# A change to a kernel

A Trainium2 kernel in raw Bass. Each change is traced through the code before it is run; then its result is given, and at the end why.

## The inputs

From the reference program:

~~~python
kernel_name = 'mk_gnn_ffn_d1_gnn_r8_32d505'
~~~

The reference program's inputs, by name, type and shape:

~~~text
x: float32 [6250, 256]
src: int32 [200000]
dst: int32 [200000]
edge_type_16: int32 [200000]
edge_weight1: float32 [200000, 1]
L0_gnn_weight: float32 [8, 256, 256]
L0_gnn_w_comp: float32 [16, 8]
L0_gnn_h_bias: float32 [256]
L0_gnn_loop_weight: float32 [256, 256]
L0_ffn_gate_w: float32 [256, 16]
L0_ffn_gate_b: float32 [16]
L0_ffn_w1: float32 [16, 256, 512]
L0_ffn_b1: float32 [16, 512]
L0_ffn_w2: float32 [16, 512, 256]
L0_ffn_b2: float32 [16, 256]
L0_ffn_gamma: float32 [256]
L0_ffn_beta: float32 [256]
~~~

## The kernel

This version passes the check below. Parts that the changes do not touch are left out, as marked.

~~~python
import numpy as np
import concourse.bass as bass
from concourse import mybir
from concourse.alu_op_type import AluOpType as ALU
F32 = mybir.dt.float32
BF16 = mybir.dt.bfloat16
I32 = mybir.dt.int32
ACT = mybir.ActivationFunctionType
AX = mybir.AxisListType
P = 128
N, H = 6250, 256
E = 200000
R, B = 16, 8
X, F, K = 16, 512, 2
EPS = 1e-5
HC, FC = H // P, F // P
WIN = 16
# ... lines 18 to 23 left out
NT2 = -(-NW // TW)
# ... lines 25 to 29 left out
NT = 2 * NT2
LANES = P // R
NBLK = 1568
# ... lines 33 to 45 left out
SC = -(-STEPS // CS) * CS
# ... lines 47 to 50 left out
assert sum(n for _, n, _ in CHUNK) == TURNS - FIRST and all(n % NS == 0 for _, n, _ in CHUNK) and FIRST % NS == 0
# ... lines 52 to 65 left out
CTL = 20
assert U <= 2 * NB - 1 and NWP % 2 == 0 and TW % 4 == 0 and WL % 4 == 0
RB = 56
GB = 14
ROWS = 8
AHEAD = 4
IB = 2 * (RB // GB)
EG = 2
CTL_PART = (84, 72, 64, 60)
assert NBLK % RB == 0 and RB % GB == 0 and RB % ROWS == 0 and AHEAD < ROWS and sum(CTL_PART) == TURNS and all(n % NS == 0 for n in CTL_PART)
assert all(t + n <= 8 * i <= TURNS for t, n, i in CHUNK)
# ... lines 77 to 83 stand in the diff
assert SLOTS % SB == 0 and SB % XS == 0 and SB % 2 == 0
def at_least_one(e, loaded, held):
    for to, of in zip(held, loaded):
        e.reg_alu(to, of, 1, ALU.max)
    return held
def clear_semaphores(nc):
# ... lines 90 to 110 left out
        self.eng, self.sem, self.base, self.n = eng, sem, 0, 0
    def add(self, ins):
        self.n += 1
        return ins.then_inc(self.sem, 1)
# ... lines 115 to 121 left out
def turns(e, n, body, ch=None):
# ... lines 123 to 131 left out
        ch.base, ch.n = base + n0 + i * per, 0
        body(i)
        assert ch.n == per
    ch.base, ch.n = base, n0 + n * per
def later(i):
    return not isinstance(i, int) or i > 0
# ... lines 138 to 149 left out
        self.ctl = dram("ctl_rows", (TURNS * CTL,), I32)
        self.pairs = dram("pair_rows", (TURNS,), I32)
# ... lines 152 to 156 left out
class EdgeBlocks:
    TYP, DST, WGT = range(3)
# ... lines 159 to 175 left out
XQ = [(q * 5, min(q * 5 + 5, NT2 - 1)) for q in range(5)]
def row_stats(e, xt, st, s_st, t0, t1):
    for t in range(t0, t1):
        for m in range(2):
            e.bn_stats(st[:, 2 * t + m, :], xt[:, t, m * H:(m + 1) * H]).then_inc(s_st, 1)
def edges_in(nc, d, x, src, dst, typ, wgt, unsorted, xt, s_x):
    from contextlib import ExitStack
    ctx = ExitStack()
    with ctx:
        def sb(name, shape, dt=F32):
            return ctx.enter_context(nc.sbuf_tensor(name, shape, dt))
        def sem(name):
            return ctx.enter_context(nc.semaphore(name))
# ... lines 189 to 191 left out
        st, mv = sb("st", [P, NT, 6]), sb("mv", [P, NT, 2])
        var, rstd, half, nmr = (sb(n, [P, NT]) for n in ("var", "rstd", "half", "nmr_x"))
        half_i = sb("half_i", [P, NT], I32)
        psF = ctx.enter_context(nc.psum_tensor("psF", [P, BANK], F32))
        s_pad, s_cp, s_in, s_d, s_rose, s_sum, s_xz = (sem(n) for n in ("pads", "copied", "dst_in", "dve", "rose", "summed", "x_zero"))
        s_st, s_nm = sem("x_stats"), sem("nmr")
# ... lines 198 to 201 left out
        def _(e):
# ... lines 203 to 215 left out
            e.wait_ge(s_st, NT)
# ... lines 217 to 226 left out
            e.tensor_scalar(nmr[:, :], nmr[:, :], -1.0, None, ALU.mult).then_inc(s_nm, 1)
# ... lines 228 to 235 left out
            e.wait_ge(s_sum, 1)
# ... lines 237 to 241 left out
        def _(e):
            e.wait_ge(s_rose, 1)
            e.matmul(psF[0:1, 0:1], rose[:, :], ones[:, :], start=True, stop=True).then_inc(s_sum, 1)
# ... lines 245 to 273 left out
def sort_edges(nc, d, src, dst, typ, wgt, unsorted, s_sent):
    from contextlib import ExitStack
    ctx = ExitStack()
    with ctx:
        def sb(name, shape, dt=F32):
            return ctx.enter_context(nc.sbuf_tensor(name, shape, dt))
        def sem(name):
            return ctx.enter_context(nc.semaphore(name))
        D = len(s_sent)
# ... lines 283 to 301 left out
        s_in, s_c, s_d, s_cnt, s_sum = sem("in"), sem("const"), sem("dve"), sem("counted"), sem("summed")
# ... lines 303 to 309 left out
        def _(e):
            with if_unsorted(e):
                for c, a in enumerate((src, dst, typ)):
                    e.dma_start(ids[:, c, :], a.rearrange("(p n) -> p n", p=EC)).then_inc(s_in, 16)
                e.dma_start(wf[:, :], wgt.rearrange("(p n) -> p n", p=EC)).then_inc(s_in, 16)
# ... lines 315 to 328 left out
        def _(e):
            with if_unsorted(e):
                e.iota(win_no[:, :], [[1, NW]], base=0, channel_multiplier=0, allow_small_or_imprecise_dtypes=True).then_inc(s_c, 1)
                e.iota(tri_i[:, :], [[1, EC]], base=0, channel_multiplier=-1, allow_small_or_imprecise_dtypes=True).then_inc(s_c, 1)
                with e.Fori(0, EL // D) as i:
                    for k in range(D):
                        e.wait_ge(s_rd, D * i + k + 1)
                        e.sem_inc(s_p, 1)
                        e.indirect_dma_start(d.rec, bass.IndirectOffsetOnAxis(ap=to[k][:, 0:1], axis=0), row[k][:, :], None).then_inc(s_sent[k], 16)
        @blk.tensor
        def _(e):
            with if_unsorted(e):
                e.wait_ge(s_cnt, 1)
                e.matmul(psC[0:EC, 0:NW], ones[:, :], place[:, :], start=True, stop=True)
                e.matmul(psB[0:EC, 0:NW], tri[:, :], place[:, :], start=True, stop=True).then_inc(s_sum, 1)
        @blk.vector
        def _(e):
            with if_unsorted(e):
# ... lines 347 to 363 left out
                e.wait_ge(s_sum, 1)
# ... lines 365 to 381 left out
                def columns(i):
                    for k in range(D):
# ... lines 384 to 386 left out
                        e.tensor_copy(row[k][:, :], rec[:, bass.ds(D * i + k, 1), :].rearrange("p i c -> p (i c)")).then_inc(s_rd, 1)
# ... lines 388 to 392 left out
def steps(nc, d, ident, tables, room, pairs, jcol, wcol, spread, srcT, xt, s_feat, w_comp, wcd, halfs, win_n):
    from contextlib import ExitStack
    ctx = ExitStack()
    with ctx:
        def sb(name, shape, dt=F32):
            return ctx.enter_context(nc.sbuf_tensor(name, shape, dt))
        def sem(name):
            return ctx.enter_context(nc.semaphore(name))
# ... lines 401 to 422 left out
        ps = [pb(f"psS{i}") for i in range(4)]
        psJ = pb("psJ")
        psR = [pb(f"psR{i}") for i in range(2)]
        s_sti, s_room, s_first = sem("start_i"), sem("room"), sem("first")
        s_c, s_d, s_st, s_sg, s_cnt, s_j, s_jc = (sem(n) for n in ("const", "dve", "started", "signed", "counted", "jrow", "jcol"))
# ... lines 428 to 432 left out
        def _(e):
# ... lines 434 to 445 left out
            with nc.allow_non_contiguous_dma("a word of every GB-th block"):
                e.dma_start(room[0:1, RB // GB - 1:RB // GB - 1 + NBLK // GB].unsqueeze(2), d.starts.rearrange("(o m g) -> o m g", o=1, g=GB)[:, :, 0:1]).then_inc(s_room, 16)
# ... lines 448 to 460 left out
        def _(e):
            def signs(k):
# ... lines 463 to 465 left out
                e.activation(signed[k % 2][:, :], step_no[0:EP, :], ACT.Sign, bias=start_n[:, i:i + 1]).then_inc(s_sg, 1)
# ... lines 467 to 471 left out
            e.activation(src_f[:, :], src[:, :], ACT.Copy, bias=float(N - 1), scale=-1.0).then_inc(s_srcf, 1)
            for k in range(2, len(SIGNED)):
                signs(k)
            for q in range(4):
                n = min(4, EB - 4 * q)
                e.wait_ge(s_col, q + 1)
                e.copy(srcT[:, :].rearrange("n (p i) -> n i p", i=EB)[:, 4 * q:4 * q + n, :], psR[q % 2][:, 0:n * EP].rearrange("n (i p) -> n i p", i=n)).then_inc(s_colr, 1)
        @blk.vector
        def _(e):
# ... lines 481 to 485 left out
            e.memset(room[:, :], 1).then_inc(s_sti, 1)
# ... lines 487 to 494 left out
            for k, i in enumerate(plain):
                if k >= 2:
                    e.wait_ge(s_cnt, plain[k - 2] + 1)
                e.tensor_scalar(started[k % 2][:, :], step_no[0:EP, :], start[:, i:i + 1], None, ALU.is_ge).then_inc(s_st, 1)
# ... lines 499 to 511 left out
        def _(e):
            e.wait_ge(s_d, 3)
            def started_sum(i):
# ... lines 515 to 518 left out
                else:
                    k = plain.index(i)
                    e.wait_ge(s_st, k + 1)
# ... lines 522 to 543 left out
def expand(nc, d, wcd, halfs, win_n, ident, tables, wend, pairs, jcol, wcol, spread, dstS, wgtS, coefS, s_got, s_feat, srcT, rows, s_row):
    from contextlib import ExitStack
    ctx = ExitStack()
    with ctx:
        def sb(name, shape, dt=F32):
            return ctx.enter_context(nc.sbuf_tensor(name, shape, dt))
        def sem(name):
            return ctx.enter_context(nc.semaphore(name))
        def pb(name):
            return [ctx.enter_context(nc.psum_tensor(f"{name}{i}", [P, BANK], F32)) for i in range(2)]
        GR = 8
        edge = [sb(f"edge{g}", [P, 3, P], I32) for g in range(GR)]
        typ, dst = ([edge[g][:, k, :] for g in range(GR)] for k in (EdgeBlocks.TYP, EdgeBlocks.DST))
        wgt = [edge[g][:, EdgeBlocks.WGT, :].bitcast(F32) for g in range(GR)]
# ... lines 558 to 583 left out
        s_js, s_cz, s_ctl = sem("js"), sem("ctl_ready"), sem("ctl")
# ... lines 585 to 595 left out
        def _(e):
# ... lines 597 to 599 left out
            def ahead(j):
                if j >= AHEAD:
                    e.wait_ge(s_row[(j - AHEAD) % ROWS], 16 * ((j - AHEAD) // ROWS + 1))
                e.indirect_dma_start(rows[:, j * H:(j + 1) * H], None, d.feat, bass.IndirectOffsetOnAxis(ap=srcT[:, j:j + 1], axis=0)).then_inc(s_row[j % ROWS], 16)
            for g in range(SG):
# ... lines 605 to 610 left out
                e.indirect_dma_start(edge[g % GR][:, :, :].rearrange("p k n -> p (k n)"), None, d.edges.rearrange("j k n -> j (k n)"),
                                     bass.IndirectOffsetOnAxis(ap=jcol[:, g:g + 1], axis=0)).then_inc(s_got[g % GR], 16)
# ... lines 613 to 620 left out
        def _(e):
# ... lines 622 to 625 left out
            e.dma_start(d.ctl.rearrange("(p n) -> p n", p=CP), rows_c[:, :, :].rearrange("p t c -> p (t c)")).then_inc(s_ctl, 16)
            e.dma_start(d.pairs.rearrange("(p n) -> p n", p=CP), rows_p[:, :, :].rearrange("p t c -> p (t c)")).then_inc(s_ctl, 16)
            e.wait_ge(s_ctl, 32)
            for q, n in enumerate(CTL_PART):
                t0 = sum(CTL_PART[0:q])
                e.dma_start(tables[32 * q:32 * q + 1, 0:n * CTL], d.ctl[t0 * CTL:(t0 + n) * CTL].rearrange("(o n) -> o n", o=1)).then_inc(s_ctl, 16)
            e.dma_start(pairs[:, 2:TURNS // 2 + 2, :].rearrange("o t c -> o (t c)"), d.pairs.rearrange("(o n) -> o n", o=1)).then_inc(s_ctl, 16)
            def coefs_out(n):
                e.wait_ge(s_co, n + 1)
                if n < NEAR:
                    e.dma_start(d.coef[:, 0:(NEAR * CS - LATE) * B], coefS[:, LATE * B:NEAR * CS * B]).then_inc(s_near, 16)
# ... lines 637 to 648 left out
        def _(e):
# ... lines 650 to 654 left out
            def group(g):
# ... lines 656 to 658 left out
                e.copy(wgtS[:, g * P:g * P + n], psT[g % 2][:, P:P + n]).then_inc(s_tc, 1)
# ... lines 660 to 665 left out
            for n in range(total):
# ... lines 667 to 672 left out
                if OP0 <= n < OP0 + EB:
# ... lines 674 to 678 left out
                    e.activation(opened[i % 2][:, :], win_no[0:EP, :], ACT.Sign, bias=win_n[:, i:i + 1]).then_inc(s_op, 1)
        @blk.tensor
        def _(e):
            def group(g):
# ... lines 683 to 687 left out
                e.transpose(psT[g % 2][:, P:2 * P], wgt[g % GR][:, :], ident[:, :]).then_inc(s_tp, 1)
# ... lines 689 to 718 left out
        def _(e):
# ... lines 720 to 795 left out
            ch(e.scalar_tensor_tensor(wend[:, 0:NWP // 2 - 1], second(win_no), float(EP * EB // 2), second(psN), ALU.add, ALU.add))
            ends = wend[:, 0:NWP // 2 - 1]
            ch(whole_turns(e, ch, ends, ends, ends))
            ch(e.memset(wend[:, NWP // 2 - 1:WPAD // 2], TURNS))
def moments(e, ch, st, mv, n):
    ch(e.tensor_tensor(mv[:, :, 0], st[:, :, 1], st[:, :, 4], ALU.add))
    ch(e.tensor_scalar(mv[:, :, 0], mv[:, :, 0], 0.5, None, ALU.mult))
    ch(e.tensor_tensor(mv[:, :, 1], st[:, :, 1], st[:, :, 4], ALU.subtract))
    ch(e.tensor_tensor(mv[:, :, 1], mv[:, :, 1], mv[:, :, 1], ALU.mult))
    ch(e.tensor_scalar(mv[:, :, 1], mv[:, :, 1], 0.25, None, ALU.mult))
    ch(e.tensor_tensor(st[:, :, 2], st[:, :, 2], st[:, :, 5], ALU.add))
    ch(e.scalar_tensor_tensor(mv[:, :, 1], st[:, :, 2], 1.0 / n, mv[:, :, 1], ALU.mult, ALU.add))
def identity(nc, ident, ident_i):
    with nc.semaphore("id_i") as s_i, nc.Block() as blk:
        @blk.gpsimd
        def _(e):
            e.iota(ident_i[:, :], [[1, P]], base=0, channel_multiplier=-1, allow_small_or_imprecise_dtypes=True).then_inc(s_i, 1)
        @blk.vector
# ... lines 814 to 820 stand in the diff
        def sb(name, shape, dt=F32):
            return ctx.enter_context(nc.sbuf_tensor(name, shape, dt))
        def sem(name):
            return ctx.enter_context(nc.semaphore(name))
        zero = sb("zero", [P, H])
        S = [sb(f"S{h}", [P, U * ZC]) for h in range(NS)]
# ... lines 827 to 835 left out
        mv = small[:, 12:16].rearrange("p (m k) -> p m k", m=2)
# ... lines 837 to 849 left out
        s_ft, s_xr, s_tile, s_gr, s_y, s_st = sem("ft_in"), sem("xr_in"), sem("tile_done"), sem("tile_read"), sem("y_done"), sem("rows_st")
# ... lines 851 to 855 left out
        def _(e):
            for c in range(HC):
                e.dma_start(wb[:, c, :, :], a["L0_gnn_weight"].rearrange("b (c p) o -> c p b o", p=P)[c, :, :, :]).then_inc(s_w, 16)
            e.dma_start(lw[:, :, :], a["L0_gnn_loop_weight"].rearrange("(c p) o -> p c o", p=P)).then_inc(s_w, 16)
            e.dma_start(hb[:, :], a["L0_gnn_h_bias"].partition_broadcast(P)).then_inc(s_w, 16)
            e.dma_start(choice[0][:, :], a["L0_ffn_gate_b"].partition_broadcast(P)).then_inc(s_gb, 16)
            e.dma_start(gw[:, :, :], a["L0_ffn_gate_w"].rearrange("(c p) e -> p c e", p=P)).then_inc(s_w, 16)
            def rows_in(i):
                for j in range(RB):
                    e.wait_ge(s_row[j % ROWS], i * (RB // ROWS * 16) + (j // ROWS + 1) * 16)
                    e.sem_inc(s_in, 1)
            i0 = 0
            for k, (t, n, i1) in enumerate(CHUNK):
# ... lines 869 to 872 left out
                e.dma_start(coefS[:, c], d.coef[:, c]).then_inc(s_late[k], 16)
# ... lines 874 to 877 left out
        def _(e):
            regs, room_held = ([e.alloc_register(f"{n}{q}") for q in range(IB)] for n in ("room", "room_held"))
            e.iota(choice[1][:, :], [[1, X]], base=-X, channel_multiplier=0, allow_small_or_imprecise_dtypes=True).then_inc(s_xno, 1)
            e.iota(node.rearrange("p (m n) -> p m n", m=2), [[1, 2], [2, WIN // 2]], base=0, channel_multiplier=0, allow_small_or_imprecise_dtypes=True).then_inc(s_node, 1)
            def blocks(group):
                if group % IB == 0 or group == EG:
                    i = group // IB
                    e.load(regs, room[0:1, i * IB:(i + 1) * IB])
# ... lines 886 to 889 left out
                for j in range(group * GB, (group + 1) * GB):
                    e.wait_ge(s_in, j - AHEAD + 1)
                    e.indirect_dma_start(rows[:, j % RB * H:(j % RB + 1) * H], None, d.feat, bass.IndirectOffsetOnAxis(ap=srcT[:, j:j + 1], axis=0)).then_inc(s_row[j % ROWS], 16)
            for group in range(EG, NBLK // GB):
                blocks(group)
        @blk.vector
# ... lines 896 to 914 stand in the diff
                e.wait_ge(s_st, 32 * tile1)
                ch(e.tensor_tensor(y[0:Q, :, :], psG[0:Q, :].rearrange("p (m f) -> p m f", m=2), hb[0:Q, :].unsqueeze(1).to_broadcast([Q, 2, H]), ALU.add))
                e.sem_inc(s_gr, 1)
                e.wait_ge(s_xr, 16 * tile1)
                ch(e.scalar_tensor_tensor(h[0:Q, :, :].rearrange(flat), y[0:Q, :, :].rearrange(flat), 0.0, h[0:Q, :, :].rearrange(flat), ALU.max, ALU.add))
                for m in range(2):
                    ch.add(e.bn_stats(st[0:Q, m, :], h[0:Q, m, :]))
                ch.wait()
                e.sem_inc(s_wt, 1)
# ... lines 924 to 930 stand in the diff
                ch(e.tensor_scalar(r.bitcast(I32), ri[0:Q, :], -1.0, float(0x5f3759df), ALU.mult, ALU.add))
                for _ in range(3):
                    ch(e.tensor_tensor(t, v, r, ALU.mult))
                    ch(e.tensor_tensor(t, t, r, ALU.mult))
# ... lines 935 to 941 stand in the diff
            regs, look_held = [e.alloc_register(f"look{k}") for k in range(2)], [e.alloc_register("look_held")]
            def look(i):
                e.load(regs, pairs[0:1, bass.ds(i, 1), :])
                with e.If(e.snap(regs[0], min_val=0, max_val=1)):
                    nodes(e.snap(at_least_one(e, regs[1:2], look_held)[0], min_val=1, max_val=NT2), P)
            def pair(i, t0, c0, h0):
# ... lines 948 to 950 left out
                e.tensor_tensor(both, dstS[:, bass.ds(turn * U, 2 * U)].unsqueeze(2).to_broadcast([P, 2 * U, WIN]),
                                node_h.unsqueeze(1).to_broadcast([P, 2 * U, WIN]), ALU.is_equal).then_inc(s_hot, 1)
                e.wait_ge(s_hot, turn + 1)
                e.tensor_tensor(both, both, wgtS[:, bass.ds(turn * U, 2 * U)].unsqueeze(2).to_broadcast([P, 2 * U, WIN]), ALU.mult).then_inc(s_hot, 1)
                for h in range(2):
# ... lines 956 to 959 left out
                    e.tensor_tensor(S[h0 + h][:, :].rearrange("p (s b n) -> p s b n", s=U, b=B), both[:, h * U:(h + 1) * U, :].unsqueeze(2).to_broadcast([P, U, B, WIN]),
                                    coefS[:, bass.ds((i * NS + (c0 + h0 + h)) * U * B, U * B)].rearrange("p (s b) -> p s b", b=B).unsqueeze(3).to_broadcast([P, U, B, WIN]),
# ... lines 962 to 986 left out
        def _(e):
# ... lines 988 to 995 left out
            def y_columns(base, n, turn, Q):
                e.wait_ge(s_y, turn)
# ... lines 998 to 1010 left out
            def f_columns(tile1, Q):
                e.wait_ge(s_ft, tile1 * 16)
                e.wait_ge(s_gr, tile1)
# ... lines 1014 to 1018 left out
            def tile_product(tile1, nw):
                e.wait_ge(s_w, 16 * (HC + 3))
                e.wait_ge(s_z, tile1 * (TW // 2) if nw == TW else (tile1 - 1) * (TW // 2) + nw // 2)
# ... lines 1022 to 1029 left out
                Q = nw * WIN // 2
# ... lines 1031 to 1045 left out
                e.wait_ge(s_fev, tile1)
# ... lines 1047 to 1079 left out
        def _(e):
            e.wait_ge(s_zr, 1)
            def features_in(t, Q):
                e.dma_start(fts[0:Q, :], d.feat[bass.ds(t * GN2, 2 * Q), :].rearrange("(p m) f -> p (m f)", m=2)).then_inc(s_ft, 16)
            def rows_in(t, nw):
                if nw == TW:
                    e.dma_start(h[:, :, :], a["x"][bass.ds(t * GN2, GN2), :].rearrange("(p m) f -> p m f", m=2)).then_inc(s_xr, 16)
                else:
                    e.dma_start(h[0:TAIL, :, :], a["x"][t * GN2:N, :].rearrange("(p m) f -> p m f", m=2)).then_inc(s_xr, 16)
            def rows_out(t, Q):
                for to, of in ((d.y[1:NPAD + 1, :], y), (d.h, h)):
                    e.dma_start(to[bass.ds(t * GN2, 2 * Q), :].rearrange("(p m) f -> p m f", m=2), of[0:Q, :, :]).then_inc(s_st, 16)
# ... lines 1092 to 1094 left out
            def columns_out(to, of, Q, done):
                if Q == P:
                    e.copy(to[:, :], of[:, :]).then_inc(done, 1)
                else:
                    e.copy(to[:, :].rearrange("p (c q) -> p c q", q=P)[:, :, 0:Q], of[:, :].rearrange("p (c q) -> p c q", q=P)[:, :, 0:Q]).then_inc(done, 1)
            def logits_out(base, n, t, Q):
                of = filled(base, n)
                e.copy(logit[0:Q, bass.ds(2 * t, 2), :].rearrange("p m e -> p (m e)"), of[0:Q, 0:2 * X]).then_inc(s_ev, 1)
            features_in(0, P)
            rows_in(0, TW)
            for to in (d.y, d.two):
                e.dma_start(to[0:1, :], zero[0:1, :]).then_inc(s_st, 16)
            regs, ends = ([e.alloc_register(f"{n}{k}") for k in range(TW // 2)] for n in ("end", "end_held"))
            def tiles(t, nw):
# ... lines 1109 to 1122 left out
                if later(t):
                    e.wait_ge(s_y, t + 1)
# ... lines 1125 to 1135 left out
                if later(t):
                    e.wait_ge(s_st, 32 * (t + 1))
# ... lines 1138 to 1143 left out
            e.wait_ge(s_y, NT2 + 1)
# ... lines 1145 to 1148 left out
            e.wait_ge(s_st, 32 * (NT2 + 1))
EARLY = NT - 6
def chosen(e, ch, logits, choice, work, t0, t1):
    gb, xno, best, hot, both = choice
    logit, tmp, pick = work
# ... lines 1154 to 1173 left out
def route(nc, choice, ident, w1, w2, logits, w1s, w2s, s_win, wgt, slot_x, at_rows):
    from contextlib import ExitStack
    ctx = ExitStack()
    with ctx:
        def sb(name, shape, dt=F32):
            return ctx.enter_context(nc.sbuf_tensor(name, shape, dt))
        def sem(name):
            return ctx.enter_context(nc.semaphore(name))
        gb, xno, best, hot, both = choice
        logit = sb("logit_b", [P, NT - EARLY, X])
        few = sb("few", [P, NT - EARLY, X])
        diff = sb("diff", [P, NT])
        sd = sb("sd2", [P, NT])
# ... lines 1187 to 1190 left out
        part = sb("part", [P, 1])
# ... lines 1192 to 1207 left out
        lo, hi, row = (sb(n, [P, NT, K]) for n in ("pos_lo", "pos_hi", "row_no"))
        GT = 5
        in_lane = [sb(f"in_lane{k}", [P, GT * K, P]) for k in range(2)]
        D = 4
# ... lines 1212 to 1224 left out
        Q = [(0, X // 2), (X // 2, X)]
# ... lines 1226 to 1244 left out
        def _(e):
            e.iota(lane[:, :], [[1, P]], base=0, channel_multiplier=0, allow_small_or_imprecise_dtypes=True).then_inc(s_c, 1)
            e.iota(part[:, :], [[0, 1]], base=0, channel_multiplier=1, allow_small_or_imprecise_dtypes=True).then_inc(s_c, 1)
# ... lines 1248 to 1251 left out
        def _(e):
# ... lines 1253 to 1260 left out
            e.matmul(psX[0:1, 0:P], sx[:, 0:1], ident[:, :], start=True, stop=True).then_inc(s_sxt, 1)
# ... lines 1262 to 1270 left out
        def _(e):
            e.wait_ge(s_df, 1)
            e.activation(sd[:, :], diff[:, :], ACT.Exp).then_inc(s_e, 1)
            e.wait_ge(s_hi, 1)
            for j in range(NT * K):
# ... lines 1276 to 1281 left out
                e.activation(off[n % 2][:, :], tile_no[:, :], ACT.Abs, bias=hi_n[:, t, k:k + 1]).then_inc(s_off, 1)
# ... lines 1283 to 1285 left out
                e.activation(tile_of(j), off[n % 2][:, :], ACT.Relu, bias=row[:, t, k:k + 1], scale=-32768.0).then_inc(s_tileA, 1)
        @blk.vector
        def _(e):
# ... lines 1289 to 1345 left out
            for j in range(NT * K):
# ... lines 1347 to 1357 left out
                e.tensor_scalar(tile_of(j), tile_no[:, :], hi[:, t, k:k + 1], row[:, t, k:k + 1], ALU.is_equal, ALU.mult).then_inc(s_tile, 1)
# ... lines 1359 to 1368 left out
def experts(nc, d, b1, b2, w1s, w2s, s_win, ident, slot_x, at_rows, s_in, s_out, kept):
    from contextlib import ExitStack
    ctx = ExitStack()
    with ctx:
        def sb(name, shape, dt=F32):
            return ctx.enter_context(nc.sbuf_tensor(name, shape, dt))
        def sem(name):
            return ctx.enter_context(nc.semaphore(name))
        def pb(name):
            return ctx.enter_context(nc.psum_tensor(name, [P, BANK], F32))
        b1r = sb("b1_rows", [X * FC, P])
        b1T = sb("b1T", [P, X * FC])
        b2b = sb("b2_b", [P, X * H])
        xs = [sb(f"xs{k}", [P, H]) for k in range(XS)]
        xT = [sb(f"xT{k}", [P, H]) for k in range(2)]
# ... lines 1384 to 1394 stand in the diff
        def _(e):
            e.dma_start(b1r[:, :], b1.rearrange("e (c p) -> (e c) p", p=P)).then_inc(s_b, 16)
            e.dma_start(b2b[:, :], b2.rearrange("e f -> (e f)").partition_broadcast(P)).then_inc(s_b2, 16)
            for s in s_win:
                e.wait_ge(s, 16 * (HC + FC))
                e.sem_inc(s_wx, 1)
            for t in range(HK):
                e.dma_start(kept[:, t, :], d.h[t * GN2:(t + 1) * GN2, :].rearrange("(p m) f -> p (m f)", m=2)).then_inc(s_kept, 16)
            e.wait_ge(s_kept, 16 * HK)
        def load_experts(e, at, n):
            e.load(n, slot_x[0:1, bass.ds(at, len(n))])
            return [e.snap(r, min_val=0, max_val=X - 1) for r in n]
        @blk.gpsimd
# ... lines 1408 to 1414 stand in the diff
                e.indirect_dma_start(d.two, bass.IndirectOffsetOnAxis(ap=at_rows[:, n + 4, 1:2], axis=0), os_[n % 2][:, :], None).then_inc(s_out[n % 2], 16)
            for n in range(XS + 2):
                fetch(n)
            for n in range(SLOTS):
                if n + XS + 2 < SLOTS + 2:
                    fetch(n + XS + 2)
# ... lines 1421 to 1423 left out
            for k in range(XS):
                e.wait_ge(s_in[k], 16 * len(range(k, SLOTS + 2, XS)))
        @blk.scalar
        def _(e):
            regs = [e.alloc_register(f"ax{k}") for k in range(SB)]
            e.wait_ge(s_b1, 1)
            def relu(n, k, wait, ex):
                e.wait_ge(s_h, n + 1)
                if wait:
                    e.wait_ge(s_o, n - 1)
                for c in range(FC):
                    last = e.activation(hT[k][:, c * P:(c + 1) * P], psH[k][:, c * P:(c + 1) * P], ACT.Relu, bias=b1T[:, bass.ds(ex * FC + c, 1)])
                last.then_inc(s_hc, 1)
            relu(0, 0, False, load_experts(e, 0, regs[0:1])[0])
            def slots(i):
                ex = load_experts(e, SB * i + 1, regs)
                for k in range(SB):
                    relu(SB * i + k + 1, (k + 1) % 2, later(i) or k >= 1, ex[k])
            turns(e, SLOTS // SB, slots)
        @blk.tensor
        def _(e):
            def x_tp(n, k, q, turn, wait):
                e.wait_ge(s_in[q], 16 * (turn + 1))
                if wait:
                    e.wait_ge(s_xc, n - 1)
                for c in range(HC):
                    last = e.transpose(psX[k][:, c * P:(c + 1) * P], xs[q][:, c * P:(c + 1) * P], ident[:, :])
                last.then_inc(s_xt, 1)
            def h_mm(n, k, wait):
                e.wait_ge(s_xc, n + 1)
                e.wait_ge(s_w1, n + 1)
                if wait:
                    e.wait_ge(s_hc, n - 1)
# ... lines 1457 to 1460 left out
                last.then_inc(s_h, 1)
            def o_mm(n, k, wait, ex):
                e.wait_ge(s_hc, n + 1)
                if wait:
                    e.wait_ge(s_oc, n - 1)
                for c in range(FC):
                    last = e.matmul(psO[k][:, 0:H], hT[k][:, c * P:(c + 1) * P], w2s[:, bass.ds(ex, 1), c, :].rearrange("p e f -> p (e f)"), start=(c == 0), stop=(c == FC - 1))
                last.then_inc(s_o, 1)
            regs = [e.alloc_register(f"ex{k}") for k in range(SB)]
            e.wait_ge(s_b, 16)
            e.transpose(psB[:, 0:X * FC], b1r[:, :], ident[0:X * FC, 0:X * FC]).then_inc(s_bt, 1)
            x_tp(0, 0, 0, 0, False)
            x_tp(1, 1, 1, 0, False)
            h_mm(0, 0, False)
            def slots(i):
                ex = load_experts(e, SB * i, regs)
                for k in range(SB):
                    n = SB * i + k
                    x_tp(n + 2, k % 2, (k + 2) % XS, SB // XS * i + (k + 2) // XS, True)
                    h_mm(n + 1, (k + 1) % 2, later(i) or k >= 1)
                    o_mm(n, k % 2, later(i) or k >= 2, ex[k])
            turns(e, SLOTS // SB, slots)
        @blk.vector
        def _(e):
            regs, part_held = [e.alloc_register(f"gx{k}") for k in range(SB + 2)], e.alloc_register("part_held")
            e.wait_ge(s_bt, 1)
            e.tensor_copy(b1T[:, :], psB[:, 0:X * FC]).then_inc(s_b1, 1)
            def copy_x(n, k, wait):
                e.wait_ge(s_xt, n + 1)
                if wait:
                    e.wait_ge(s_h, n - 1)
                e.tensor_copy(xT[k][:, :], psX[k][:, 0:H]).then_inc(s_xc, 1)
            def copy_w1(k, ex):
# ... lines 1494 to 1516 stand in the diff
        D = 5
        LAG = 2
        def sb(name, shape, dt=F32):
            return ctx.enter_context(nc.sbuf_tensor(name, shape, dt))
# ... lines 1521 to 1529 stand in the diff
        st = [sb(f"st3{k}", [P, 2, 6]) for k in range(D)]
        mv = [sb(f"mv3{k}", [P, 2, 2]) for k in range(D)]
# ... lines 1532 to 1539 stand in the diff
        def part(m):
            return slice(m * H, (m + 1) * H)
        def rows_of(t):
            return kept[:, t, :] if t < HK else hi[t % D][:, :]
        def rows_here(e, t):
            if t >= HK:
                e.wait_ge(s_hi[t % D], 16 * len(range(t % D + -(-(HK - t % D) // D) * D, t + 1, D)))
        def nodes_of(t):
            return TAIL if t == NT2 - 1 else P
        def pairs_of(rows, t, n):
            return rows[t * GN2:t * GN2 + 2 * n, :].rearrange("(p m) f -> p (m f)", m=2)
        @blk.sync
        def _(e):
            def load(t):
                k, n = t % D, nodes_of(t)
                if t >= HK:
                    e.dma_start(hi[k][0:n, :], pairs_of(d.h, t, n)).then_inc(s_hi[k], 16)
                e.dma_start(g[k][0:n, :], pairs_of(two, t, n)).then_inc(s_g[k], 16)
            for t in range(D):
                load(t)
# ... lines 1560 to 1574 stand in the diff
                for m in M:
# ... lines 1576 to 1595 stand in the diff
            for t in range(NT2):
                k = t % D
                if t >= D:
# ... lines 1599 to 1609 stand in the diff
            e.wait_ge(s_w, 32)
            def with_beta(t):
                k = t % D
# ... lines 1613 to 1637 stand in the diff
                for m in M:
                    last = e.bn_stats(st[k][:, m, :], ps[k][:, part(m)])
# ... lines 1640 to 1667 stand in the diff
                    stats(t)
                if t >= LAG:
                    scaled(t - LAG)
# ... lines 1671 to 1678 stand in the diff
        def sb(name, shape, dt=F32):
            return ctx.enter_context(nc.sbuf_tensor(name, shape, dt))
        def far(name, shape, dt=F32):
            return pre.enter_context(nc.sbuf_tensor(name, shape, dt, side="right"))
        def sem(name):
            return ctx.enter_context(nc.semaphore(name))
        words = [n * CTL for n in CTL_PART]
        own = [0, WPAD // 2, (RB + NBLK) // GB, TURNS + 4]
        tables = sb("tables", [97, max(n + k for n, k in zip(words, own))], I32)
        srcT = sb("srcT", [P, NBLK], I32)
        rows = sb("rows", [P, RB * H])
        dstS = sb("dstS", [P, SC], BF16)
        wgtS = sb("wgtS", [P, SC])
        s_x, s_feat, s_w = [sem(f"xt_in{q}") for q in range(len(XQ) + 1)], sem("feat_st"), sem("weights")
        ctl = [tables[32 * q:32 * q + 1, 0:n].rearrange("o (t c) -> o t c", c=CTL) for q, n in enumerate(words)]
        wend, room, pairs = (tables[32 * q:32 * q + 1, words[q]:words[q] + own[q]] for q in range(1, 4))
        pairs = pairs.rearrange("o (t c) -> o t c", c=2)
        with pre:
            xt = rows[:, 0:NT2 * 2 * H].rearrange("p (t f) -> p t f", t=NT2)
            wcd, halfs, win_n = far("wcd", [P, LANES * B]), far("halfs", [EP, P], BF16), far("win_neg", [EP, EB])
            jcol, wcol, spread = far("jcol", [P, SG], I32), far("wcol", [P, SG]), far("spread", [P, P * R], BF16)
            edges = (a["src"], a["dst"], a["edge_type_16"], a["edge_weight1"].rearrange("n o -> (n o)"))
            with nc.sbuf_tensor("unsorted", [1, 1], I32) as unsorted:
                edges_in(nc, d, a["x"], *edges, unsorted, xt, s_x)
                sort_edges(nc, d, *edges, unsorted, sent)
            steps(nc, d, ident, tables, room, pairs, jcol, wcol, spread, srcT, xt, s_feat, a["L0_gnn_w_comp"], wcd, halfs, win_n)
# ... lines 1705 to 1711 stand in the diff
    d = Scratch(nc)
    with ctx:
        def sb(name, shape, dt=F32):
            return ctx.enter_context(nc.sbuf_tensor(name, shape, dt))
        def sems(name, n):
# ... lines 1717 to 1729 stand in the diff
        at_rows = sb("at_rows", [P, SLOTS + 4, 2], I32)
        kept = sb("kept_h", [P, HK, 2 * H])
# ... lines 1732 to 1738 stand in the diff
MIRRORED = ("x", "src", "dst", "edge_type_16", "edge_weight1")
def kernel(**inputs):
    import numpy as _np
    import concourse.bacc as _bacc
    from concourse import mybir as _mybir
# ... lines 1744 to 1752 left out
~~~

## The check

Each version is built for the chip and then run in the instruction-level simulator with its race detector on. The run must end, and the outputs must be finite and agree with the reference within bounds. A version can fail by a data race, a semaphore race, a deadlock, NaN or inf, wrong values, a read of memory that it has not written, or a refusal by the build. The simulator fills memory that was never written with NaN and refuses most reads of bytes that still belong to an earlier tile.

## Change 1, to the kernel above

~~~diff
--- before.py
+++ after.py
@@ -77,7 +77,7 @@
 SLOTS = (N * K + X * (P - 1)) // P
 SLOTS += SLOTS % 2
 DUMP = K * (NPAD + 1)
-HK = 14
+HK = 13
 assert DUMP < 32768
 SB = 6
 XS = 3
@@ -814,7 +814,7 @@
         def _(e):
             e.wait_ge(s_i, 1)
             e.tensor_scalar(ident[:, :], ident_i[:, :], 0.0, None, ALU.is_equal)
-def graph_layer(nc, d, a, ctl, pairs, room, wend, srcT, dstS, wgtS, coefS, ident, wb, lw, hb, gw, s_w, logit, choice, mean, rstd, rows, s_row):
+def graph_layer(nc, d, a, ctl, pairs, room, wend, srcT, dstS, wgtS, coefS, ident, wb, lw, hb, gw, s_w, logit, choice, rows, s_row):
     from contextlib import ExitStack
     ctx = ExitStack()
     with ctx:
@@ -896,19 +896,16 @@
         def _(e):
             e.memset(zero[:, :], 0.0).then_inc(s_zr, 1)
             e.memset(logit[:, :, :], 0.0)
-            e.memset(mean[:, :], 0.0)
-            e.memset(rstd[:, :], 0.0)
             e.memset(y[:, :, :], 0.0).then_inc(s_y, 1)
             e.sem_inc(s_gr, 1)
             e.wait_ge(s_node, 1)
             e.tensor_copy(node_h, node).then_inc(s_node, 1)
             e.wait_ge(s_node, 2)
-            PER = 22
+            PER = 21
             e.sem_inc(s_dve, PER)
             def nodes(tile1, Q):
                 ch = Chain(e, s_dve)
                 ch.base = tile1 * PER
-                t2 = (tile1 - 1) * 2
                 flat = "p m f -> p (m f)"
                 e.wait_ge(s_w, 16 * (HC + 3))
                 e.wait_ge(s_tile, tile1)
@@ -924,7 +921,6 @@
                 for m in range(2):
                     ch.add(e.bn_aggr(mv[0:Q, m, :], st[0:Q, m, :]))
                 ch.wait()
-                ch.add(e.tensor_copy(mean[0:Q, bass.ds(t2, 2)], mv[0:Q, :, 0]))
                 ch(e.tensor_scalar(ve[0:Q, :], mv[0:Q, :, 1], EPS, None, ALU.add))
                 v, r, t = ve[0:Q, :], rr[0:Q, :], r0[0:Q, :]
                 ch(e.tensor_single_scalar(ri[0:Q, :], v.bitcast(I32), 1, ALU.arith_shift_right))
@@ -935,7 +931,6 @@
                     ch(e.tensor_scalar(t, t, -0.5, 1.5, ALU.mult, ALU.add))
                     ch(e.tensor_tensor(r, t, r, ALU.mult))
                 assert ch.n == PER
-                e.tensor_copy(rstd[0:Q, bass.ds(t2, 2)], r)
                 for m in range(2):
                     last = e.tensor_scalar(y[0:Q, m, :], h[0:Q, m, :], mv[0:Q, m, 0:1], rr[0:Q, m:m + 1], ALU.subtract, ALU.mult)
                 last.then_inc(s_y, 1)
@@ -1384,11 +1379,12 @@
         w1x = [sb(f"w1x{k}", [P, HC * F]) for k in range(2)]
         hT = [sb(f"hT{k}", [P, F]) for k in range(2)]
         os_ = [sb(f"os{k}", [P, H]) for k in range(2)]
+        xb = [sb(f"xb{k}", [P, H]) for k in range(XS)]
         psX, psH, psO = ([pb(f"{n}{k}") for k in range(2)] for n in ("psX", "psH", "psO"))
         psB = pb("psB1")
         s_b, s_b2, s_bt, s_b1, s_wx = (sem(n) for n in ("b", "b2", "b1_tp", "b1T", "w_come"))
         s_kept = sem("kept")
-        s_xt, s_xc, s_w1, s_h, s_hc, s_o, s_oc = (sem(n) for n in ("x_tp", "x_cp", "w1_cp", "h_mm", "h_relu", "o_mm", "o_cp"))
+        s_xt, s_xc, s_xb, s_w1, s_h, s_hc, s_o, s_oc = (sem(n) for n in ("x_tp", "x_cp", "x_plus_b2", "w1_cp", "h_mm", "h_relu", "o_mm", "o_cp"))
         EG = X // len(s_win)
         blk = ctx.enter_context(nc.Block())
         @blk.sync
@@ -1408,7 +1404,7 @@
         def _(e):
             def fetch(n):
                 if n >= XS:
-                    e.wait_ge(s_xt, n - XS + 1)
+                    e.wait_ge(s_xb, n - XS + 1)
                 e.indirect_dma_start(xs[n % XS][:, :], None, d.y, bass.IndirectOffsetOnAxis(ap=at_rows[:, n, 0:1], axis=0)).then_inc(s_in[n % XS], 16)
             def scatter(n):
                 e.wait_ge(s_oc, n + 1)
@@ -1494,23 +1490,31 @@
                 e.reg_alu(part_held, ex // EG + 1, 1, ALU.max)
                 e.wait_ge(s_wx, part_held)
                 e.tensor_copy(w1x[k][:, :], w1s[:, bass.ds(ex, 1), :, :].rearrange("p e c f -> p (e c f)")).then_inc(s_w1, 1)
+            def plus_b2(q, ex):
+                e.tensor_tensor(xb[q][:, :], xs[q][:, :], b2b[:, bass.ds(ex * H, H)], ALU.add).then_inc(s_xb, 1)
             ex = load_experts(e, 0, regs[0:2])
             for k in range(2):
                 copy_x(k, k, False)
                 copy_w1(k, ex[k])
             e.wait_ge(s_b2, 16)
+            for k in range(2):
+                plus_b2(k, ex[k])
             def slots(i):
                 ex = load_experts(e, SB * i, regs)
                 for j in range(SB):
                     n, k = SB * i + j, j % 2
                     copy_x(n + 2, k, True)
                     copy_w1(k, ex[2 + j])
+                    if later(i) or j >= 1:
+                        e.wait_ge(s_oc, SB * i + j)
+                    plus_b2((j + 2) % XS, ex[2 + j])
                     if later(i) or j >= 2:
                         e.wait_ge(s_out[k], 16 * (SB // 2 * i + j // 2))
+                    e.wait_ge(s_xb, n + 1)
                     e.wait_ge(s_o, n + 1)
-                    e.tensor_tensor(os_[k][:, :], psO[k][:, 0:H], b2b[:, bass.ds(ex[j] * H, H)], ALU.add).then_inc(s_oc, 1)
+                    e.tensor_tensor(os_[k][:, :], psO[k][:, 0:H], xb[j % XS][:, :], ALU.add).then_inc(s_oc, 1)
             turns(e, SLOTS // SB, slots)
-def combine(nc, d, kept, ident, mean, rstd, wgt, gamma, beta, out):
+def combine(nc, d, kept, ident, wgt, gamma, beta, out):
     from contextlib import ExitStack
     ctx = ExitStack()
     with ctx:
@@ -1521,9 +1525,8 @@
         def sems(name, n=D):
             return [ctx.enter_context(nc.semaphore(f"{name}{k}")) for k in range(n)]
         gm, bt = sb("gm", [P, H]), sb("bt", [P, H])
-        nmr = sb("nmr", [P, NT])
         eps = sb("eps", [P, 1])
-        hi, hb, y, a, o = ([sb(f"{n}{k}", [P, 2 * H]) for k in range(D)] for n in ("hi", "hbt", "yc", "ac", "oc"))
+        hi, hb, a, o = ([sb(f"{n}{k}", [P, 2 * H]) for k in range(D)] for n in ("hi", "hbt", "ac", "oc"))
         g = [sb(f"g{k}", [P, 2 * K * H]) for k in range(D)]
         dg = [sb(f"dg{k}", [P, 2 * K, P]) for k in range(D)]
         ps = [ctx.enter_context(nc.psum_tensor(f"psSum{k}", [P, BANK], F32)) for k in range(D)]
@@ -1532,8 +1535,8 @@
         sdv = [sb(f"sd3{k}", [P, 2]) for k in range(D)]
         rs = [sb(f"rs3{k}", [P, 2]) for k in range(D)]
         s_hi, s_g, s_st = sems("hi"), sems("g"), sems("st")
-        (s_w, s_y, s_dg, s_sum, s_bn, s_mv, s_sd, s_rs, s_a, s_hb, s_o, s_n) = (ctx.enter_context(nc.semaphore(n)) for n in
-                                                         ("gb", "y", "diagonal", "sum", "bn", "mv", "sd", "rs", "a", "hb", "o", "nmr"))
+        (s_w, s_dg, s_sum, s_bn, s_mv, s_sd, s_rs, s_a, s_hb, s_o, s_og, s_as, s_n) = (ctx.enter_context(nc.semaphore(n)) for n in
+                                                         ("gb", "diagonal", "sum", "bn", "mv", "sd", "rs", "a", "hb", "o", "o_pool", "a_scaled", "eps"))
         two = d.two[0:DUMP, :].rearrange("(n k) f -> n (k f)", k=K)[1:NPAD + 1, :]
         M = range(2)
         blk = ctx.enter_context(nc.Block())
@@ -1560,15 +1563,23 @@
                 if t == 1:
                     e.dma_start(gm[:, :], gamma.partition_broadcast(P)).then_inc(s_w, 16)
                     e.dma_start(bt[:, :], beta.partition_broadcast(P)).then_inc(s_w, 16)
-            for t in range(D, NT2):
-                e.wait_ge(s_hb, t - D + 1)
-                e.wait_ge(s_y, t - D + 1)
-                e.wait_ge(s_sum, t - D + 1)
-                load(t)
+            def rows_out(t):
+                k, n = t % D, nodes_of(t)
+                e.wait_ge(s_o, t + 1)
+                e.wait_ge(s_og, t + 1)
+                e.dma_start(pairs_of(out, t, n), o[k][0:n, :]).then_inc(s_st[k], 16)
+            for t in range(D, NT2 + D):
+                if t < NT2:
+                    e.wait_ge(s_hb, t - D + 1)
+                    e.wait_ge(s_sum, t - D + 1)
+                    load(t)
+                rows_out(t - D)
+            for k in range(D):
+                e.wait_ge(s_st[k], 16 * len(range(k, NT2, D)))
         @blk.scalar
         def _(e):
-            e.wait_ge(s_n, 2)
-            def rows_and_diagonals(t):
+            e.wait_ge(s_n, 1)
+            def diagonals(t):
                 k = t % D
                 if t >= D:
                     e.wait_ge(s_sum, t - D + 1)
@@ -1576,20 +1587,23 @@
                     for j in range(K):
                         last = e.activation(dg[k][:, m * K + j, :], ident[:, :], ACT.Copy, scale=wgt[:, 2 * t + m, j:j + 1])
                 last.then_inc(s_dg, 1)
-                rows_here(e, t)
-                for m in M:
-                    last = e.activation(y[k][:, part(m)], rows_of(t)[:, part(m)], ACT.Identity, bias=nmr[:, 2 * t + m:2 * t + m + 1], scale=rstd[:, 2 * t + m:2 * t + m + 1])
-                last.then_inc(s_y, 1)
             def deviation(t):
                 k = t % D
                 e.wait_ge(s_mv, t + 1)
                 if t >= D:
                     e.wait_ge(s_rs, t - D + 1)
                 e.activation(sdv[k][:, :], mv[k][:, :, 1], ACT.Sqrt, bias=eps[:, 0:1]).then_inc(s_sd, 1)
-            for t in range(NT2 + LAG):
+            def scaled_half(t):
+                k = t % D
+                e.wait_ge(s_a, t + 1)
+                e.wait_ge(s_rs, t + 1)
+                e.activation(a[k][:, part(1)], a[k][:, part(1)], ACT.Copy, scale=rs[k][:, 1:2]).then_inc(s_as, 1)
+            for t in range(NT2 + LAG + 1):
                 if t < NT2:
-                    rows_and_diagonals(t)
-                if t >= LAG:
+                    diagonals(t)
+                if t >= LAG + 1:
+                    scaled_half(t - LAG - 1)
+                if LAG <= t < NT2 + LAG:
                     deviation(t - LAG)
         @blk.tensor
         def _(e):
@@ -1599,11 +1613,9 @@
                     e.wait_ge(s_a, t - D + 1)
                 e.wait_ge(s_dg, t + 1)
                 e.wait_ge(s_g[k], 16 * (t // D + 1))
-                e.wait_ge(s_y, t + 1)
                 for m in M:
                     for j in range(K):
-                        e.matmul(ps[k][:, part(m)], dg[k][:, m * K + j, :], g[k][:, (m * K + j) * H:(m * K + j + 1) * H], start=(j == 0), stop=False)
-                    last = e.matmul(ps[k][:, part(m)], ident[:, :], y[k][:, part(m)], start=False, stop=True)
+                        last = e.matmul(ps[k][:, part(m)], dg[k][:, m * K + j, :], g[k][:, (m * K + j) * H:(m * K + j + 1) * H], start=(j == 0), stop=(j == K - 1))
                 last.then_inc(s_sum, 1)
         @blk.gpsimd
         def _(e):
@@ -1613,25 +1625,23 @@
                 rows_here(e, t)
                 if t >= D:
                     e.wait_ge(s_o, t - D + 1)
+                    e.wait_ge(s_og, t - D + 1)
                 e.tensor_tensor(hb[k][:, :].rearrange("p (m f) -> p m f", m=2), rows_of(t).rearrange("p (m f) -> p m f", m=2),
                                 bt[:, :].unsqueeze(1).to_broadcast([P, 2, H]), ALU.add).then_inc(s_hb, 1)
-            def rows_out(t):
-                k, n = t % D, nodes_of(t)
-                e.wait_ge(s_o, t + 1)
-                e.dma_start(pairs_of(out, t, n), o[k][0:n, :]).then_inc(s_st[k], 16)
-            for t in range(NT2 + LAG + 1):
+            def shifted(t, m):
+                k = t % D
+                e.wait_ge(s_as, t + 1)
+                if t >= D:
+                    e.wait_ge(s_st[k], 16 * (t // D))
+                e.tensor_tensor(o[k][:, part(m)], a[k][:, part(m)], hb[k][:, part(m)], ALU.add).then_inc(s_og, 1)
+            for t in range(NT2 + LAG):
                 if t < NT2:
                     with_beta(t)
-                if t >= LAG + 1:
-                    rows_out(t - LAG - 1)
-            for k in range(D):
-                e.wait_ge(s_st[k], 16 * len(range(k, NT2, D)))
+                if t >= LAG:
+                    shifted(t - LAG, 1)
         @blk.vector
         def _(e):
             e.memset(eps[:, :], EPS).then_inc(s_n, 1)
-            e.tensor_tensor(nmr[:, :], mean[:, 0:NT], rstd[:, 0:NT], ALU.mult).then_inc(s_bn, 1)
-            e.wait_ge(s_bn, 1)
-            e.tensor_scalar(nmr[:, :], nmr[:, :], -1.0, None, ALU.mult).then_inc(s_n, 1)
             def stats(t):
                 k = t % D
                 e.wait_ge(s_sum, t + 1)
@@ -1640,28 +1650,28 @@
                 last.then_inc(s_bn, 1)
             def moments_of(t):
                 k = t % D
-                e.wait_ge(s_bn, t + 2)
+                e.wait_ge(s_bn, t + 1)
                 for m in M:
                     last = e.bn_aggr(mv[k][:, m, :], st[k][:, m, :])
                 last.then_inc(s_mv, 1)
             def scaled(t):
                 k = t % D
                 e.wait_ge(s_mv, t + 1)
+                if t >= D:
+                    e.wait_ge(s_og, t - D + 1)
                 for m in M:
                     last = e.scalar_tensor_tensor(a[k][:, part(m)], ps[k][:, part(m)], mv[k][:, m, 0:1], gm[:, :], ALU.subtract, ALU.mult)
                 last.then_inc(s_a, 1)
                 e.wait_ge(s_sd, t + 1)
                 e.reciprocal(rs[k][:, :], sdv[k][:, :]).then_inc(s_rs, 1)
-            def shifted(t):
+            def shifted(t, m):
                 k = t % D
                 e.wait_ge(s_a, t + 1)
                 e.wait_ge(s_rs, t + 1)
                 e.wait_ge(s_hb, t + 1)
                 if t >= D:
                     e.wait_ge(s_st[k], 16 * (t // D))
-                for m in M:
-                    last = e.scalar_tensor_tensor(o[k][:, part(m)], a[k][:, part(m)], rs[k][:, m:m + 1], hb[k][:, part(m)], ALU.mult, ALU.add)
-                last.then_inc(s_o, 1)
+                e.scalar_tensor_tensor(o[k][:, part(m)], a[k][:, part(m)], rs[k][:, m:m + 1], hb[k][:, part(m)], ALU.mult, ALU.add).then_inc(s_o, 1)
             e.wait_ge(s_w, 32)
             for t in range(NT2 + LAG):
                 if t < NT2:
@@ -1671,8 +1681,8 @@
                 if t < NT2:
                     moments_of(t)
                 if t >= LAG:
-                    shifted(t - LAG)
-def gnn(nc, d, a, ident, sent, got, s_row, logit, choice, mean, rstd):
+                    shifted(t - LAG, 0)
+def gnn(nc, d, a, ident, sent, got, s_row, logit, choice):
     from contextlib import ExitStack
     ctx, pre = ExitStack(), ExitStack()
     with ctx:
@@ -1705,7 +1715,7 @@
             coefS = sb("coefS", [P, NEAR * CS * B])
             expand(nc, d, wcd, halfs, win_n, ident, tables, wend, pairs, jcol, wcol, spread, dstS, wgtS, coefS, got, s_feat, srcT, rows, s_row)
         wb, lw, hb, gw = sb("wb", [P, HC, B, H]), sb("lw", [P, HC, H]), sb("hb", [P, H]), sb("gw", [P, HC, X])
-        graph_layer(nc, d, a, ctl, pairs, room, wend, srcT, dstS, wgtS, coefS, ident, wb, lw, hb, gw, s_w, logit, choice, mean, rstd, rows, s_row)
+        graph_layer(nc, d, a, ctl, pairs, room, wend, srcT, dstS, wgtS, coefS, ident, wb, lw, hb, gw, s_w, logit, choice, rows, s_row)
 def program(nc, a, out):
     from contextlib import ExitStack
     ctx = ExitStack()
@@ -1717,13 +1727,12 @@
             return [ctx.enter_context(nc.semaphore(f"{name}{k}")) for k in range(n)]
         ident = sb("ident", [P, P])
         logit = sb("logit", [P, NT + 2, X])
-        mean, rstd = sb("mean", [P, NT]), sb("rstd_h", [P, NT])
         choice = (sb("gb", [P, X]), sb("xno", [P, X]), [sb(f"best{k}", [P, NT]) for k in range(K)],
                   [sb(f"choice{k}", [P, NT, X]) for k in range(K)], sb("both", [P, X, NT], BF16))
         sent, got, s_row, s_xin, s_out, s_win = sems("sorted", 2), sems("got", 8), sems("row", ROWS), sems("x_in", XS), sems("x_out", 2), sems("w_in", 4)
         with nc.sbuf_tensor("ident_i", [P, P], F32) as ident_i:
             identity(nc, ident, ident_i)
-        gnn(nc, d, a, ident, sent, got, s_row, logit, choice, mean, rstd)
+        gnn(nc, d, a, ident, sent, got, s_row, logit, choice)
         clear_semaphores(nc)
         wgt = sb("wgt", [P, NT, K])
         slot_x = sb("slot_x", [1, SLOTS + 4], I32)
@@ -1732,7 +1741,7 @@
         with nc.sbuf_tensor("w1s", [P, X, HC, F], F32) as w1s, nc.sbuf_tensor("w2s", [P, X, FC, H], F32) as w2s:
             route(nc, choice, ident, a["L0_ffn_w1"], a["L0_ffn_w2"], logit, w1s, w2s, s_win, wgt, slot_x, at_rows)
             experts(nc, d, a["L0_ffn_b1"], a["L0_ffn_b2"], w1s, w2s, s_win, ident, slot_x, at_rows, s_xin, s_out, kept)
-        combine(nc, d, kept, ident, mean, rstd, wgt, a["L0_ffn_gamma"], a["L0_ffn_beta"], out)
+        combine(nc, d, kept, ident, wgt, a["L0_ffn_gamma"], a["L0_ffn_beta"], out)
 INPUTS = ["x", "src", "dst", "edge_type_16", "edge_weight1", "L0_gnn_weight", "L0_gnn_w_comp", "L0_gnn_h_bias",
           "L0_gnn_loop_weight", "L0_ffn_gate_w", "L0_ffn_gate_b", "L0_ffn_w1", "L0_ffn_b1", "L0_ffn_w2", "L0_ffn_b2",
           "L0_ffn_gamma", "L0_ffn_beta"]
~~~

### Trace

1. The diff, hunk by hunk.
   - `HK` goes from 14 to 13: `kept` shrinks and the `s_kept` counts fall.
   - `graph_layer` loses `mean`, `rstd`, two memsets and two copies; `PER` goes from 22 to 21.
   - `experts` gains `xb` (XS tiles of [P,H]) and `s_xb`. `fetch` waits on `s_xb`, and the output adds `xb` instead of `b2b`.
   - `combine` drops `nmr`, `y` and `s_y`, and gains `s_og` and `s_as`. Stores move from gpsimd to sync.
   - The affine tail is split: vector does part 0; scalar scales part 1 and gpsimd adds `hb` to it.
   - The matmul group loses its identity product. Signatures follow.

2. Arithmetic. The old sum held `y = h*rstd - mean*rstd` once. Now each expert row carries `xs`, the same normalised row read from `d.y`. The result agrees if the two weights sum to 1. `diff` feeds one `ACT.Exp`, which fits a two-way softmax, but the lines that write `wgt` are left out. Nothing printed contradicts it.

3. `PER`. In `nodes`: y 1, h 2, `bn_stats` 4, `bn_aggr` 6, `ve` 7, `ri` 8, `r` 9, then 3 × 4 = 12 more, giving 21. `assert ch.n == PER` holds. The removed copies carried no wait of their own.

4. Space during `experts`, in bytes per partition.
   - `w1s` and `w2s` 131072; `kept` 13 × 2048 = 26624; `b2b` 16384; `w1x` 8192.
   - `hT` 4096; `xs` 3072; `xb` 3072; `xT` 2048; `os_` 2048; `b1r` and `b1T` 768.
   - `at_rows` 944; `logit` 3328; `choice` 8528; `ident` 512; `slot_x` 472; `wgt` 400.
   - The sum is 211560. The Trainium skill's SBUF page leaves about 208 KiB, so about 1,200 bytes remain before any padding. With `HK` at 14 it would be 213608, so the cut pays for `xb`.

5. Does `fetch(n)` overwrite `xs` too early? It waits `e.wait_ge(s_xb, n - XS + 1)`, so `plus_b2(n-3)` is complete. On vector that follows `copy_x(n-3)`, which waited `s_xt`, so the transpose has read it too. Both readers are covered.

6. `xb` reuse. `SLOTS` = 14532//128 = 113, made 114, or 19 turns of 6.
   - Slot n=1 writes `xb[0]` for item 3; its old reader is the add of item 0, and `s_oc >= 1` covers it.
   - A middle slot n=6 (i=1, j=0) writes index 2, item 8; the old reader is item 5, and `s_oc >= 6` covers it.
   - The last, n=113, writes item 115, and `s_oc >= 113` covers the add of item 112.
   - The add reads `xb[j % XS]` after `s_xb >= n + 1`.

7. Can the experts stall? `fetch(3)` and `fetch(4)` need `s_xb` 1 and 2, from the prologue, which needs `s_in[0..1]`, weights and `s_b2`, none behind those fetches. In the loop `fetch(n+5)` needs item n+2, fetched earlier, and adds up to n-1, whose `s_out` wait needs only scatters up to n-3. No cycle appears.

8. PSUM in `combine`. Each half runs j=0 with `start`, j=1 with `stop`. The second half's `start` clears the bank's bits after the first half is finished, and bits are not data. Bank reuse waits `s_a`.

9. `HK` = 13 in `rows_here`: t=13 gives 3 + 2·5 = 13, one load, 16. t=18 gives 32. These match the loads.

10. Counters. `s_n` is 1, from `eps` alone, and scalar waits 1. The removed `nmr` product took one count of `s_bn`, so `moments_of` waiting t+1 is right.

11. `combine` progress. Vector `scaled(5)` waits `s_og >= 1`: gpsimd `shifted(0,1)` at its trip 2, which needs `s_as >= 1` from scalar trip 3, which needs `scaled(0)` and `diagonals(3)`. Sync `rows_out(0)` follows `load(5)`, which needs `s_hb` 1 and `s_sum` 1. At the end scalar trip 27 scales tile 24, gpsimd trip 26 adds it, and sync stores it. No cycle.

12. Cross-engine reuse. `a[k]`: vector rewrites it after `s_og`, which follows `s_as`. `rs[k]`: the same wait precedes `reciprocal`. `o[k]`: both writers wait `s_st[k]`, and the store waits `s_o` and `s_og`. `g[k]` and `hi[k]` reload after `s_sum` and `s_hb`; the second reader, scalar, is gone.

13. `hb[k]`. Its writer is gpsimd: `with_beta(t)` ends in `.then_inc(s_hb, 1)`. Vector's reader has `e.wait_ge(s_hb, t + 1)`. The new gpsimd reader, `e.tensor_tensor(o[k][:, part(m)], a[k][:, part(m)], hb[k][:, part(m)], ALU.add)`, waits only on `s_as` and, from t=5, on `s_st[k]`. Does some other wait bring the completion of `with_beta(t)`?
   - Trip 2, t=0: `s_as >= 1` comes from scalar after `s_a >= 1` and `s_rs >= 1`. Vector reached `scaled(0)` through `stats(0..2)` and `moments_of(0..1)`, with no `s_hb` wait; its first is in `shifted(0, 0)`, after `scaled(0)`.
   - Trip 12, t=10: `s_rs >= 11` follows vector's `shifted(9, 0)`, which waited `s_hb >= 10`, tile 9 only. `with_beta(12)` waited `s_og >= 8`, which covers `shifted(7)`, issued before `with_beta(10)`. `s_o >= 8` and the `s_st` wait are older still. `load(12)` on sync waited `s_hb >= 8`.
   - Trip 26, t=24: `s_rs >= 25` brings `s_hb >= 24`, one short of 25.
   So every tile's read of `hb` rests on gpsimd issue order alone.

14. Is issue order enough? The Trainium skill's GPSIMD page says completion holds back only what waits on the semaphore; it does not hold back the next Pool instruction. Its proven stale case is a read of partitions another core wrote. Here reader and writer cover the same partitions on the same cores, so that case does not directly apply, and no page promises that a core's write has landed before its own later read. The code elsewhere guards same-engine pairs even at a distance: `e.wait_ge(s_xb, n + 1)` on vector, and `e.wait_ge(s_og, t - D + 1)` for gpsimd's own reads of `hb`. This read-after-write alone has no such wait.

15. Weighing. Space, counters, experts and deadlock close. The one open place is the gpsimd `hb` read after `with_beta`, present in all 25 tiles. If the detector orders Pool with itself, the version passes; if it asks for a semaphore, it reports a race at the first tile. The forecast leans to a data race on `hb0`.

Verdict before the run: it fails with a data race (chance of passing: 43 in 100).

### Result

The version failed with a data race.

~~~text
RaceCondition: Single-core race (core 0)
READ(hbt0) without proper synchronization with prior op WRITE(hbt0) which is Pool instruction #1839, but this READ is only synchronized with Pool instructions through #1838.
Prior Instruction I-21701 :  PL TensorTensor wait:S[gb]>=32 out=[dt.float32@hbt0_set:[[512, 128], [1, 512]]] in=[dt.float32@kept_h_set:[[6656, 128], [1, 512]], dt.float32@bt_set:[[256, 128], [0, 2], [1, 256]]] op=AluOpType.add  update:S[hb]++1
Current Instruction I-21705 :  PL TensorTensor wait:S[a_scaled]>=1 out=[dt.float32@oc0_set+256:[[512, 128], [1, 256]]] in=[dt.float32@ac0_set+256:[[512, 128], [1, 256]], dt.float32@hbt0_set+256:[[512, 128], [1, 256]]] op=AluOpType.add  update:S[o_pool]++1
~~~

## Trying a fix

Steps 13 and 14 found this fault. The READ of `hbt0` by I-21705 is gpsimd's `shifted(0, 1)`, which waited only on `a_scaled`. The WRITE by I-21701, Pool #1839, is `with_beta(0)`. The repair can supply `s_hb >= t + 1` in gpsimd's `shifted`.

~~~diff
--- before.py
+++ after.py
@@ -1632,4 +1632,5 @@
                 k = t % D
                 e.wait_ge(s_as, t + 1)
+                e.wait_ge(s_hb, t + 1)
                 if t >= D:
                     e.wait_ge(s_st[k], 16 * (t // D))
~~~

`with_beta(t)` is issued two trips before `shifted(t, 1)` and adds the count now waited for, so the read is ordered in all 25 tiles and no cycle forms. No space or count changes. The remaining risk is a fault that the race hid: the new order of the stores on sync, the in-place scaling of `a`, or wrong values if the left-out weights do not sum to 1. Those reuse chains close on recount, so a pass is likely. Chance of passing: 88 in 100.

The patched version passed the check.

The pass confirms that the added wait on `s_hb` ends the race and that no other fault was hidden behind it for this check; the patched version was not run on a chip. The patch cures the fault: `s_hb >= t + 1` is the completion of the write that the read needs. It gives up only Pool overlap of that read with an unfinished `with_beta(t)`; the split tail stays.

## Why change 1 failed

The deciding rule comes from the message: a Pool read of bytes that an earlier Pool instruction wrote must be synchronized with that write's completion, and queue order does not count. In the starting kernel vector alone read `hb`, behind `e.wait_ge(s_hb, t + 1)`, so every read was covered.

Harm on a chip is unclear and not run. Both instructions start at partition 0 and span 128 partitions, so each Q7 core reads what it wrote itself, while the stale reads on the Trainium skill's GPSIMD page are across cores.

The trace in hindsight. The forecast was right. Step 13 decided it: it followed `s_as` back through `s_a` and `s_rs` and found the `s_hb` count one short or absent at each tile it tried. The recount agrees.

Steps 14 and 15 left open whether Pool issue order suffices, on the chip and for the checker; the message settles that for the checker it does not. It does not settle the chip.

Step 2 rested on left-out lines for `wgt`; the patched version's pass agrees with its softmax reading. That pass also supports the closings on space, `xb` reuse and progress.

To carry over. When part of an operation moves to the engine that produces one of its inputs, check that the consumer's old wait on that producer's semaphore moves too, or that another wait or an explicit drain brings the write's completion, since on Pool the checker does not accept issue order for a read after a write.
